# A change to a kernel

A Trainium2 kernel in Tile for eight cores. Each change is traced through the code before it is run; then its result is given, and at the end why.

## The inputs

From the reference program:

~~~python
kernel_name = 'mk_early_fusion_d1_tok_img1024_r4_8daf4b'
~~~

The reference program's inputs, by name, type and shape, before any split over the cores:

~~~text
x: bfloat16 [32, 3, 96, 96]
txt: bfloat16 [32, 32, 256]
L0_tok_ln1_g: bfloat16 [768]
L0_tok_ln1_b: bfloat16 [768]
L0_tok_W_proj: bfloat16 [768, 256]
L0_tok_b_proj: bfloat16 [256]
L0_tok_ln2_g: bfloat16 [256]
L0_tok_ln2_b: bfloat16 [256]
L0_tok_cls_token: bfloat16 [1, 1, 256]
L0_tok_pos_emb: bfloat16 [1, 37, 256]
L0_attn_q_w: bfloat16 [16, 64, 256]
L0_attn_q_b: bfloat16 [16, 1, 64]
L0_attn_k_w: bfloat16 [16, 64, 256]
L0_attn_k_b: bfloat16 [16, 1, 64]
L0_attn_v_w: bfloat16 [16, 64, 256]
L0_attn_v_b: bfloat16 [16, 1, 64]
L0_attn_l_w: bfloat16 [256, 1024]
L0_attn_l_b: bfloat16 [1, 256]
L0_ffn_w_g: bfloat16 [256, 8]
L0_ffn_c_fc: bfloat16 [8, 256, 1024]
L0_ffn_c_proj: bfloat16 [8, 1024, 256]
~~~

## The kernel

This version passes the check below.

~~~python
from contextlib import ExitStack
from concourse import bass, mybir
BF = mybir.dt.bfloat16
F32 = mybir.dt.float32
U32 = mybir.dt.uint32
ACT = mybir.ActivationFunctionType
ALU = mybir.AluOpType
AX = mybir.AxisListType
PSUM = bass.MemoryType.PSUM
D = 256
NI = 4
S = 69
H = 16
E = 8
C = 128
CAP = 690
EPS = 1e-5
GROUPS = [list(range(8))]
P = 128
T = 3
R = 92
def input_shard_spec():
    ax = ("core_a", "core_b", "hbm")
    return {"x": (ax, None, None, None), "txt": (ax, None, None)}
def kernel(tc, ins, outs):
    with ExitStack() as ctx:
        _body(tc, tc.nc, {k: t[:] for k, t in ins.items()}, outs[0][:], ctx)
def _body(tc, nc, ins, out, ctx):
    pid = nc.gpsimd.partition_id()
    cst = ctx.enter_context(tc.tile_pool(name="cst", bufs=1))
    wk = ctx.enter_context(tc.tile_pool(name="wk", bufs=3))
    ms = ctx.enter_context(ExitStack())
    pas = ctx.enter_context(ExitStack())
    pa = pas.enter_context(tc.tile_pool(name="pa", bufs=1))
    psA = ctx.enter_context(ExitStack())
    mm = psA.enter_context(tc.tile_pool(name="mm", bufs=2, space=PSUM))
    sgp = psA.enter_context(tc.tile_pool(name="sgp", bufs=3, space=PSUM))
    dmp = psA.enter_context(tc.tile_pool(name="dmp", bufs=1, space=PSUM))
    dmy = dmp.tile([P, 512], F32, name="dmy")
    def pair(shape=(P, 2, 512), dt=F32):
        return mm.tile(list(shape), dt, name="pp", tag="pp")
    def bank(shape=(P, 512), dt=F32):
        return sgp.tile(list(shape), dt, name="sg", tag="sg")
    ms.enter_context(tc.manual_schedule())
    sync, act, vec, pool, pe_ = nc.sync, nc.scalar, nc.vector, nc.gpsimd, nc.tensor
    xv = ins["x"].rearrange("b c (h p) v -> c b h (p v)", p=16)
    xs = pa.tile([72, 1536], BF, name="xs")
    for c, eng in enumerate((sync, act, pool)):
        eng.dma_start(out=xs[c * 24:(c + 1) * 24, :], in_=xv[c])
    wp = pa.tile([P, 2, 3, D], BF, name="wp")
    sync.dma_start(out=wp[:], in_=ins["L0_tok_W_proj"].rearrange("(a q c) e -> q a (c e)", a=2, c=3))
    g1 = pa.tile([P, 2, 3], BF, name="g1")
    b1 = pa.tile([P, 2, 3], BF, name="b1")
    act.dma_start(out=g1[:], in_=ins["L0_tok_ln1_g"].rearrange("(a q c) -> q a c", a=2, c=3))
    act.dma_start(out=b1[:], in_=ins["L0_tok_ln1_b"].rearrange("(a q c) -> q a c", a=2, c=3))
    act.preload_act_table_set("natural_log_exp_and_others")
    ones = cst.tile([P, P], BF, name="ones")
    vec.memset(ones[:], 1.0)
    zr = cst.tile([P, 512], BF, name="zr")
    vec.memset(zr[:], 0.0)
    ident = cst.tile([P, P], BF, name="ident")
    pool.memset(ident[:], 1.0)
    pool.affine_select(out=ident[:], in_=ident[:], pattern=[[-1, P]], compare_op=ALU.is_equal, fill=0.0, base=0, channel_multiplier=1)
    def warm(n):
        for _ in range(n):
            pe_.matmul(dmy[:], lhsT=ones[:], rhs=zr[:], start=True, stop=True)
    tr = pa.tile([66, 2, D], BF, name="tr")
    ta = pa.tile([66, 2, D], BF, name="ta")
    tv = ins["txt"].rearrange("(g a) j d -> a j g d", a=2)
    vec.memset(ta[:], 0.0)
    for a in range(2):
        sync.dma_start(out=tr[a * 33:a * 33 + 32], in_=tv[a])
        pool.dma_start(out=tr[a * 33 + 32:a * 33 + 33], in_=ins["L0_tok_cls_token"][0].unsqueeze(1).broadcast_to([1, 2, D]))
    for a in range(2):
        pool.dma_start(out=ta[a * 33 + 32:a * 33 + 33], in_=ins["L0_tok_pos_emb"][0, 0:1, :].unsqueeze(1).broadcast_to([1, 2, D]))
    pos = pa.tile([72, D], BF, name="pos")
    for a in range(2):
        pool.dma_start(out=pos[a * 36:(a + 1) * 36, :], in_=ins["L0_tok_pos_emb"][0, 1:37, :])
    def bload(name, src, p, n, eng):
        t = pa.tile([p, n], BF, name=name)
        eng.dma_start(out=t[:], in_=src.partition_broadcast(p))
        return t
    bp = pa.tile([1, D], BF, name="bp")
    act.dma_start(out=bp[:], in_=ins["L0_tok_b_proj"].unsqueeze(0))
    g2 = bload("g2", ins["L0_tok_ln2_g"], 72, D, act)
    b2 = bload("b2", ins["L0_tok_ln2_b"], 72, D, act)
    lb = bload("lb", ins["L0_attn_l_b"].rearrange("o d -> (o d)"), 72, D, sync)
    wqkv = []
    def wload(nm):
        t = pa.tile([P, 8, D], BF, name=f"w{nm}")
        sync.dma_start(out=t[:], in_=ins[f"L0_attn_{nm}_w"].rearrange("h p d -> (h p) d").rearrange("(m r) d -> r m d", r=P))
        wqkv.append(t)
    wload("q")
    wload("k")
    qb = pa.tile([P, 8], BF, name="qb")
    kb = pa.tile([P, 8], BF, name="kb")
    sync.dma_start(out=qb[:], in_=ins["L0_attn_q_b"].rearrange("(m a) o p -> (a o p) m", a=2))
    sync.dma_start(out=kb[:], in_=ins["L0_attn_k_b"].rearrange("(m a) o p -> (a o p) m", a=2))
    wload("v")
    vb = bload("vb", ins["L0_attn_v_b"].rearrange("h o p -> (h o p)"), P, 1024, sync)
    wl = pa.tile([P, 2, 1024], BF, name="wl")
    sync.dma_start(out=wl[:], in_=ins["L0_attn_l_w"].rearrange("(a r) f -> r a f", r=P))
    wg = cst.tile([P, 2, E], BF, name="wg")
    sync.dma_start(out=wg[:], in_=ins["L0_ffn_w_g"].rearrange("(k p) e -> p k e", p=P))
    w1 = []
    w2 = []
    def eload(e):
        a = cst.tile([P, 2, 1024], BF, name=f"w1_{e}")
        b = cst.tile([P, 8, D], BF, name=f"w2_{e}")
        sync.dma_start(out=a[:], in_=ins["L0_ffn_c_fc"][e].rearrange("(k p) f -> p k f", p=P))
        sync.dma_start(out=b[:], in_=ins["L0_ffn_c_proj"][e].rearrange("(f p) d -> p f d", p=P))
        w1.append(a)
        w2.append(b)
    def rsqrt(dst, var, eps=EPS):
        act.activation(out=dst, in_=var, func=ACT.Ln, bias=eps)
        act.activation(out=dst, in_=dst, func=ACT.Exp, scale=-0.5)
    xT = pa.tile([P, 2, NI, 96], BF, name="xT")
    kT = pa.tile([P, 8, NI, 96], BF, name="kT")
    vec.memset(xT[:, :, :, S:96], 0.0)
    vec.memset(kT[:, :, :, S:96], 0.0)
    warm(7)
    xp = pa.tile([P, 2, 3, NI, 36], BF, name="xp")
    xq = pa.tile([P, 2, 3, NI, 36], BF, name="xq")
    xr = [pa.tile([72, 6, 8, 16], BF, name=f"xr{a}") for a in range(2)]
    wpg = pa.tile([P, 2, 3, D + 2], BF, name="wpg")
    g1f = pa.tile([P, 2, 3], F32, name="g1f")
    bb = pa.tile([P, 6, 72], BF, name="bb")
    pool.memset(wpg[:, :, :, D:D + 1], 1.0)
    pool.tensor_copy(out=g1f[:], in_=g1[:])
    pool.tensor_copy(out=bb[:], in_=b1[:].rearrange("p a c -> p (a c)").unsqueeze(2).broadcast_to([P, 6, 72]))
    def wscale(j, eng):
        a, c = divmod(j, 3)
        if eng is act:
            act.mul(out=wpg[:, a, c, 0:D], in_=wp[:, a, c, :], mul=g1f[:, a, c:c + 1])
        else:
            eng.tensor_scalar(out=wpg[:, a, c, 0:D], in0=wp[:, a, c, :], scalar1=g1f[:, a, c:c + 1], scalar2=None, op0=ALU.mult)
    psx = [bank((P, 1024), BF) for a in range(2)]
    for a in range(2):
        vec.tensor_copy(out=xr[a][:], in_=xs[:, a * 768:(a + 1) * 768].rearrange("p (y w q) -> p w y q", y=8, w=6))
        for w in range(6):
            pe_.transpose(psx[a][:, w * 72:(w + 1) * 72], xr[a][:, w].rearrange("p y q -> p (y q)"), ident[:72, :72])
    for a in range(2):
        pv = psx[a][:, 0:432].rearrange("p (w z h) -> p z h w", h=6, z=12)
        vec.tensor_copy(out=xp[:, a].rearrange("p c b (h w) -> p (c b) h w", w=6), in_=pv)
    for j, eng in enumerate((vec, vec, vec, vec, act, act)):
        wscale(j, eng)
    for a in range(2):
        act.activation(out=xq[:, a], in_=xp[:, a], func=ACT.Square)
    h = [pa.tile([72, D], F32, name=f"h{j}") for j in range(4)]
    tps, sps = bank(), bank()
    zp = pair()
    zb = [zp[:, 0], zp[:, 1]]
    cols = lambda t, j, g: t[:, j // 3, j % 3, 2 * g:2 * g + 2, :].rearrange("p b s -> p (b s)")
    for j in range(6):
        pe_.matmul(tps[:72, 0:D], lhsT=bb[:, j, :], rhs=wp[:, j // 3, j % 3, :], start=(j == 0), stop=False)
    pe_.matmul(tps[:72, 0:D], lhsT=ones[0:1, :72], rhs=bp[:], start=False, stop=True)
    for j in range(6):
        pe_.matmul(sps[:72, 0:D], lhsT=ones[:, :72], rhs=wpg[:, j // 3, j % 3, 0:D], start=(j == 0), stop=(j == 5))
    sT = pa.tile([72, 2, D], F32, name="sT")
    act.copy(out=sT[:, 0, :], in_=sps[:72, 0:D])
    act.copy(out=sT[:, 1, :], in_=tps[:72, 0:D])
    for g in range(2):
        for j in range(6):
            pe_.matmul(zb[g][:72, 0:D + 1], lhsT=cols(xp, j, g), rhs=wpg[:, j // 3, j % 3, 0:D + 1], start=(j == 0), stop=(j == 5))
    sm = bank()
    for g in range(2):
        for j in range(6):
            pe_.matmul(sm[:72, g:g + 1], lhsT=cols(xq, j, g), rhs=ones[:, 0:1], start=(j == 0), stop=(j == 5))
    pb = pa.tile([72, D], F32, name="pb")
    ln = {}
    def stats(key, srcs, go=True):
        p, n = srcs[0].shape[0], len(srcs)
        st = wk.tile([R, n, 6], F32, name="st" + key)
        mv = wk.tile([R, n, 2], F32, name="mv" + key)
        rs = wk.tile([R, n], F32, name="rs" + key)
        for i, src in enumerate(srcs):
            vec.bn_stats(out=st[:p, i], in_=src)
        for i in range(n):
            vec.bn_aggr(out=mv[:p, i], in_=st[:p, i])
        ln[key] = mv, rs
        if go:
            rsqrt(rs[:p], mv[:p, :, 1])
    def norm(key, i, src, dst):
        p = src.shape[0]
        mv, rs = ln[key]
        vec.tensor_scalar(out=dst, in0=src, scalar1=mv[:p, i, 0:1], scalar2=rs[:p, i:i + 1], op0=ALU.subtract, op1=ALU.mult)
    xh = {}
    def xhat(j, key):
        n = (72, 66)[j % 2]
        xh[j] = wk.tile([72, D], BF, name="xh", bufs=4)
        norm(key, j // 2, h[j][:n], xh[j][:n])
    def xtrans(kind):
        n = (72, 66)[kind]
        ps = bank((P, 2, 512), BF)
        for g in range(2):
            for k in range(2):
                pe_.transpose(ps[:, g, k * 72:k * 72 + n], xh[2 * g + kind][:n, k * P:(k + 1) * P], ident[:n, :n])
        for g in range(2):
            dst = xT[:, :, 2 * g:2 * g + 2, :]
            src = ps[:, g, 0:144].rearrange("p (k x) -> p k x", k=2)[:, :, 0:n].rearrange("p k (a b) -> p k a b", a=2)
            if kind == 0:
                vec.tensor_copy(out=dst[:, :, :, 1:37], in_=src)
            else:
                vec.tensor_copy(out=dst[:, :, :, 37:69], in_=src[:, :, :, 0:32])
                vec.tensor_copy(out=dst[:, :, :, 0:1], in_=src[:, :, :, 32:33])
    for g in range(2):
        pool.tensor_tensor(out=h[2 * g + 1][:66], in0=tr[:, g, :], in1=ta[:, g, :], op=ALU.add)
    pool.tensor_tensor(out=pb[:], in0=pos[:], in1=b2[:], op=ALU.add)
    stats("t", [h[1][:66], h[3][:66]])
    nm = wk.tile([72, 2], F32, name="nm")
    va = wk.tile([72, 2], F32, name="va")
    r1 = wk.tile([72, 2], F32, name="r1")
    for g in range(2):
        vec.tensor_scalar(out=nm[:, g:g + 1], in0=zb[g][:72, D:D + 1], scalar1=-1.0 / 768, scalar2=None, op0=ALU.mult)
    z1 = [wk.tile([72, D], F32, name=f"z1_{g}", bufs=1) for g in range(2)]
    zc = [wk.tile([72, D], F32, name=f"zc_{g}", bufs=1) for g in range(2)]
    vec.tensor_tensor(out=va[:], in0=nm[:], in1=nm[:], op=ALU.mult)
    vec.scalar_tensor_tensor(out=zc[0][:], in0=sT[:, 0, :], scalar=nm[:, 0:1], in1=zb[0][:72, 0:D], op0=ALU.mult, op1=ALU.add)
    vec.scalar_tensor_tensor(out=va[:], in0=sm[:72, 0:2], scalar=1.0 / 768, in1=va[:], op0=ALU.mult, op1=ALU.subtract)
    vec.scalar_tensor_tensor(out=zc[1][:], in0=sT[:, 0, :], scalar=nm[:, 1:2], in1=zb[1][:72, 0:D], op0=ALU.mult, op1=ALU.add)
    vec.tensor_scalar(out=va[:], in0=va[:], scalar1=0.0, scalar2=EPS, op0=ALU.max, op1=ALU.add)
    rsqrt(r1[:], va[:], 0.0)
    wT = [pa.tile([P, 2, 1024], BF, name=f"wT{i}") for i in range(3)]
    wps = {}
    def wtrans(i):
        ps = pair((P, 2, 1024), BF)
        for k in range(2):
            wps[i, k] = ps[:, k]
            for m in range(8):
                pe_.transpose(wps[i, k][:, m * P:(m + 1) * P], wqkv[i][:, m, k * P:(k + 1) * P], ident[:])
    def wevac(i, k, copy):
        copy(out=wT[i][:, k, :], in_=wps[i, k])
    wtrans(0)
    wtrans(1)
    wevac(0, 0, act.copy)
    wevac(0, 1, act.copy)
    for g in range(2):
        vec.scalar_tensor_tensor(out=z1[g][:], in0=zc[g][:], scalar=r1[:, g:g + 1], in1=sT[:, 1, :], op0=ALU.mult, op1=ALU.add)
    stats("z", [z1[0][:], z1[1][:]])
    wtrans(2)
    wevac(1, 0, act.copy)
    wevac(1, 1, act.copy)
    warm(10)
    z2 = [wk.tile([72, D], F32, name=f"z2_{g}", bufs=1) for g in range(2)]
    for g in range(2):
        vec.scalar_tensor_tensor(out=z2[g][:], in0=z1[g][:], scalar=ln["z"][0][:72, g, 0:1], in1=g2[:], op0=ALU.subtract, op1=ALU.mult)
    for g in range(2):
        vec.scalar_tensor_tensor(out=h[2 * g][:], in0=z2[g][:], scalar=ln["z"][1][:72, g:g + 1], in1=pb[:], op0=ALU.mult, op1=ALU.add)
    stats("p", [h[0][:], h[2][:]])
    xhat(1, "t")
    xhat(3, "t")
    xhat(0, "p")
    xhat(2, "p")
    wevac(2, 0, act.copy)
    xtrans(1)
    warm(1)
    xtrans(0)
    warm(2)
    wevac(2, 1, act.copy)
    lT = pa.tile([P, 8, 2, P], BF, name="lT")
    def ltrans(k):
        ps = bank((P, 1024), BF)
        for m in range(8):
            pe_.transpose(ps[:, m * P:(m + 1) * P], wl[:, k, m * P:(m + 1) * P], ident[:])
        act.copy(out=lT[:, :, k, :], in_=ps[:].rearrange("p (m r) -> p m r", m=8))
    hlc = cst.tile([R, T, D], F32, name="hlc")
    def put(src, row):
        n, o = src.shape[0], 0
        while o < n:
            t, p = divmod(row + o, R)
            c = min(n - o, R - p)
            sync.dma_start(out=hlc[p:p + c, t, :], in_=src[o:o + c])
            o += c
    for e in range(4):
        eload(e)
    for j in (1, 3, 0, 2):
        n = (72, 66)[j % 2]
        hl = pa.tile([72, D], F32, name=f"hl{j}")
        pool.tensor_tensor(out=hl[:n], in0=h[j][:n], in1=lb[:n], op=ALU.add)
        for a in range(2):
            row = (j // 2 * 2 + a) * S
            if j % 2 == 0:
                put(hl[a * 36:(a + 1) * 36], row + 1)
            else:
                put(hl[a * 33:a * 33 + 32], row + 37)
                put(hl[a * 33 + 32:a * 33 + 33], row)
    qT = pa.tile([P, 8, NI, S], BF, name="qT")
    v, vz = {}, {}
    qb8 = pa.tile([P, 8], F32, name="qb8")
    kbf = pa.tile([P, 8], F32, name="kbf")
    pool.tensor_scalar(out=qb8[:], in0=qb[:], scalar1=0.125, scalar2=None, op0=ALU.mult)
    pool.tensor_copy(out=kbf[:], in_=kb[:])
    xTc = xT[:, :, :, 0:S]
    xTp = xT[:].rearrange("p k i s -> p k (i s)")
    def qk(m):
        for i in range(2):
            ps = bank()
            for k in range(2):
                pe_.matmul(ps[:, 0:NI * S], lhsT=wT[i][:, k, m * P:(m + 1) * P], rhs=xTc[:, k], start=(k == 0), stop=(k == 1))
            pv = ps[:, 0:NI * S].rearrange("p (i s) -> p i s", s=S)
            if i == 0:
                act.activation(out=qT[:, m], in_=pv, func=ACT.Identity, bias=qb8[:, m:m + 1], scale=0.125)
            else:
                vec.tensor_scalar(out=kT[:, m, :, 0:S], in0=pv, scalar1=kbf[:, m:m + 1], scalar2=None, op0=ALU.add)
    PIECES = (((0, 0, 32, 0), (0, 32, 32, 32), (0, 64, 32, 64), (1, 0, 32, 96)),
              ((1, 32, 64, 0), (2, 0, 64, 64)),
              ((2, 64, 32, 0), (3, 0, 32, 32), (3, 32, 32, 64), (3, 64, 32, 96)))
    VPARTS = (((0, 0, 69), (1, 96, 32)), ((1, 0, 37), (2, 64, 64)), ((2, 0, 5), (3, 32, 69)))
    for t in range(T):
        for i, p0, c in VPARTS[t]:
            if (t, i) != (0, 0):
                vz[t, i] = pa.tile([P, 1024], BF, name=f"vz{t}{i}")
                pool.memset(vz[t, i][:], 0.0)
    def vproj(t, g):
        if g == 0:
            v[t] = pa.tile([P, 1024], BF, name=f"v{t}")
        ps = bank()
        for k in range(2):
            pe_.matmul(ps[:], lhsT=xTp[:, k, t * P:(t + 1) * P], rhs=wT[2][:, k, g * 512:(g + 1) * 512], start=(k == 0), stop=(k == 1))
        act.copy(out=v[t][:, g * 512:(g + 1) * 512], in_=ps[:])
    def vcopy(t):
        vec.tensor_tensor(out=v[t][:], in0=v[t][:], in1=vb[:], op=ALU.add)
        for i, p0, c in VPARTS[t]:
            if (t, i) != (0, 0):
                sync.dma_start(out=vz[t, i][p0:p0 + c], in_=v[t][p0:p0 + c])
    cT = pa.tile([P, 8, NI * S], BF, name="cT")
    exs, en, sps_, mxs, sms = {}, {}, {}, {}, {}
    def fill(ps, n):
        for _ in range(n):
            pe_.matmul(ps, lhsT=ones[:], rhs=zr[:], start=True, stop=True)
    def scores(t, g, n=0):
        sp = pair()
        fill(sp[:, 0], n)
        sps_[t, g] = sp
        for a in range(4):
            m = g * 4 + a
            for (i, s0, n, p0) in PIECES[t]:
                for par in range(2):
                    r = slice(par * 64, par * 64 + 64)
                    pe_.matmul(sp[p0:p0 + n, par, a * S:(a + 1) * S], lhsT=kT[r, m, i, s0:s0 + n], rhs=qT[r, m, i, :], start=True, stop=True)
    def smax(t, g):
        spv = sps_[t, g][:, :, 0:4 * S].rearrange("p b (a q) -> p b a q", q=S)
        mx = wk.tile([P, 2, 4], F32, name="mx")
        vec.tensor_reduce(out=mx[:], in_=spv, axis=AX.X, op=ALU.max)
        mxs[t, g] = mx
    def sexp(t, g):
        spv, mx = sps_[t, g][:, :, 0:4 * S].rearrange("p b (a q) -> p b a q", q=S), mxs[t, g]
        sd = wk.tile([P, 2, 4, S], F32, name="sd", bufs=2)
        vec.tensor_tensor(out=sd[:], in0=spv, in1=mx[:].unsqueeze(3).broadcast_to([P, 2, 4, S]), op=ALU.subtract)
        exs[t, g] = wk.tile([P, 2, 4, S], BF, name="ex", bufs=6)
        act.activation(out=exs[t, g][:], in_=sd[:], func=ACT.Exp)
    def ssum(t, g):
        sm_ = wk.tile([P, 2, 4], F32, name="sum")
        vec.tensor_reduce(out=sm_[:], in_=exs[t, g][:], axis=AX.X, op=ALU.add)
        sms[t, g] = sm_
    def scale(t, g):
        sm_ = sms[t, g]
        rc = wk.tile([P, 2, 4], F32, name="rc")
        vec.reciprocal(out=rc[:], in_=sm_[:])
        eng = vec if (t, g) == (0, 1) else pool
        en[t, g] = wk.tile([P, 2, 4, S], BF, name="en", bufs=6)
        eng.tensor_tensor(out=en[t, g][:], in0=exs[t, g][:], in1=rc[:].unsqueeze(3).broadcast_to([P, 2, 4, S]), op=ALU.mult)
    def context(i, g, copy):
        ts = [t for t in range(T) if i in [q[0] for q in VPARTS[t]]]
        cp = bank()
        for a in range(4):
            for t in ts:
                for par in range(2):
                    c = (2 * a + par) * 64
                    src, n = (v[t], S) if (t, i) == (0, 0) else (vz[t, i], P)
                    pe_.matmul(cp[par * 64:par * 64 + 64, a * S:(a + 1) * S], lhsT=src[:n, g * 512 + c:g * 512 + c + 64], rhs=en[t, g][:n, par, a, :], start=(t == ts[0]), stop=(t == ts[-1]))
        copy(out=cT[:, g * 4:(g + 1) * 4, i * S:(i + 1) * S], in_=cp[:, 0:4 * S].rearrange("p (a s) -> p a s", s=S))
    iot8 = cst.tile([R, E], F32, name="iot8")
    pool.iota(iot8[:], pattern=[[1, E]], base=0, channel_multiplier=0, allow_small_or_imprecise_dtypes=True)
    tri = cst.tile([R, R], BF, name="tri")
    pool.memset(tri[:], 1.0)
    pool.affine_select(out=tri[:], in_=tri[:], pattern=[[1, R]], compare_op=ALU.is_gt, fill=0.0, base=0, channel_multiplier=-1)
    iot = cst.tile([R, C], BF, name="iot")
    pool.iota(iot[:], pattern=[[1, C]], base=1, channel_multiplier=0, allow_small_or_imprecise_dtypes=True)
    rm_all = cst.tile([R, 8, 8], F32, name="rm_all")
    pool.memset(rm_all[:], 1.0)
    pool.affine_select(out=rm_all[:], in_=rm_all[:], pattern=[[1, 8], [-1, 8]], compare_op=ALU.is_gt, fill=0.0, base=0, channel_multiplier=0)
    rmask = cst.tile([R, 8], F32, name="rmask")
    pool.tensor_copy(out=rmask[:], in_=rm_all[:, bass.ds(pid, 1), :].rearrange("p a b -> p (a b)"))
    h2 = cst.tile([R, T, D], F32, name="h2")
    x2 = cst.tile([R, T, D], BF, name="x2")
    top = cst.tile([R, T, 8], F32, name="top")
    tix = cst.tile([R, T, 8], U32, name="tix")
    mkb = cst.tile([R, T, 3, E], BF, name="mkb")
    lg = cst.tile([R, T, E], F32, name="lg")
    x2T, lp = {}, {}
    def post1(t):
        op = bank()
        for m in range(8):
            pe_.matmul(op[:R, 0:D], lhsT=cT[:, m, t * R:(t + 1) * R], rhs=lT[:, m, :, :].rearrange("p a b -> p (a b)"), start=(m == 0), stop=(m == 7))
        vec.tensor_tensor(out=h2[:, t], in0=op[:R, 0:D], in1=hlc[:, t, :], op=ALU.add)
        stats(f"f{t}", [h2[:, t]])
    def post2(t):
        norm(f"f{t}", 0, h2[:, t], x2[:, t])
        ps = bank((P, 1024), BF)
        for k in range(2):
            pe_.transpose(ps[:, k * R:(k + 1) * R], x2[:, t, k * P:(k + 1) * P], ident[:R, :R])
        x2T[t] = wk.tile([P, 2, R], BF, name="x2T")
        return ps
    def post3(t, ps):
        vec.tensor_copy(out=x2T[t][:].rearrange("p k r -> p (k r)"), in_=ps[:, 0:2 * R])
        lp[t] = bank()
        for k in range(2):
            pe_.matmul(lp[t][:R, 0:E], lhsT=x2T[t][:, k, :], rhs=wg[:, k, :], start=(k == 0), stop=(k == 1))
    def post4(t):
        vec.tensor_copy(out=lg[:, t], in_=lp[t][:R, 0:E])
    def post5(t):
        vec.max(out=top[:, t], in_=lg[:, t])
    def post6(t):
        vec.max_index(out=tix[:, t], in_max=top[:, t], in_values=lg[:, t])
    for m in range(4):
        qk(m)
    scores(2, 0, 2)
    smax(2, 0)
    qk(4)
    qk(5)
    scores(1, 0)
    vproj(2, 0)
    sexp(2, 0)
    smax(1, 0)
    vproj(2, 1)
    sexp(1, 0)
    qk(6)
    qk(7)
    scores(2, 1)
    smax(2, 1)
    ssum(2, 0)
    vproj(1, 0)
    sexp(2, 1)
    scale(2, 0)
    vcopy(2)
    vproj(1, 1)
    scores(1, 1)
    smax(1, 1)
    ssum(1, 0)
    vproj(0, 0)
    sexp(1, 1)
    scale(1, 0)
    vproj(0, 1)
    scores(0, 0)
    ltrans(0)
    smax(0, 0)
    vcopy(1)
    ssum(2, 1)
    sexp(0, 0)
    scale(2, 1)
    ltrans(1)
    scores(0, 1)
    warm(5)
    context(3, 0, act.copy)
    context(2, 0, act.copy)
    smax(0, 1)
    vcopy(0)
    for e in range(4, E):
        eload(e)
    ssum(1, 1)
    sexp(0, 1)
    scale(1, 1)
    warm(3)
    context(3, 1, act.copy)
    ssum(0, 0)
    scale(0, 0)
    warm(2)
    context(1, 0, act.copy)
    context(0, 0, act.copy)
    context(2, 1, act.copy)
    ssum(0, 1)
    scale(0, 1)
    context(1, 1, act.copy)
    context(0, 1, vec.tensor_copy)
    post1(2)
    post1(0)
    post1(1)
    warm(3)
    p = post2(2)
    post3(2, p)
    warm(1)
    p = post2(0)
    post4(2)
    post5(2)
    post3(0, p)
    warm(2)
    p = post2(1)
    post6(2)
    post4(0)
    post3(1, p)
    post5(0)
    post4(1)
    post6(0)
    post5(1)
    post6(1)
    vec.tensor_tensor(out=mkb[:, :, 0:2, :], in0=iot8[:].unsqueeze(1).unsqueeze(1).broadcast_to([R, T, 2, E]), in1=tix[:, :, 0:2].unsqueeze(3).broadcast_to([R, T, 2, E]), op=ALU.is_equal)
    vec.tensor_tensor(out=mkb[:, :, 2, :], in0=mkb[:, :, 0, :], in1=mkb[:, :, 1, :], op=ALU.add)
    warm(4)
    p2 = cst.tile([R, T, 2], F32, name="p2")
    pe = cst.tile([R, T], F32, name="pe")
    vec.tensor_tensor(out=pe[:], in0=top[:, :, 1], in1=top[:, :, 0], op=ALU.subtract)
    act.activation(out=pe[:], in_=pe[:], func=ACT.Exp)
    sl = cst.tile([R, T, E], F32, name="sl")
    rks = cst.tile([R, T, 2, E], F32, name="rks")
    rkb = bank()
    rk = rkb[:R, 0:T * 3 * E].rearrange("p (t a e) -> p t a e", t=T, a=3)
    for t in range(T):
        for b in range(t + 1):
            pe_.matmul(rk[:, t].rearrange("p a e -> p (a e)"), lhsT=(tri[:] if b == t else ones[:R, :R]), rhs=mkb[:, b].rearrange("p a e -> p (a e)"), start=(b == 0), stop=(b == t))
    vec.scalar_tensor_tensor(out=sl[:], in0=rk[:, :, 2, :], scalar=1.0, in1=mkb[:, :, 2, :], op0=ALU.add, op1=ALU.mult)
    act.copy(out=rks[:], in_=rk[:, :, 0:2, :])
    cn = bank()
    for b in range(T):
        pe_.matmul(cn[:, 0:2 * E], lhsT=ones[:R, :P], rhs=mkb[:, b, 0:2, :].rearrange("p a e -> p (a e)"), start=(b == 0), stop=(b == T - 1))
    cnt = cst.tile([P, 2 * E], F32, name="cnt")
    act.copy(out=cnt[:], in_=cn[:, 0:2 * E])
    warm(2)
    every = cst.tile([P, 8, 2 * E], F32, name="every")
    with tc.collective(replica_groups=GROUPS, shared_outs=[every[:]], sems=1) as cc:
        (recv,) = cc.sems
        inc = cc.remote_dma_broadcast_einops(every[:], cnt[:], remote_sem=recv, repeat="R p f -> S p R f")
        cc.wait_inc(recv, inc, acquire=[every[:]])
    psA.close()
    pas.close()
    ep = ctx.enter_context(tc.tile_pool(name="ep", bufs=3, reuse_waits="tile"))
    hp = ctx.enter_context(tc.tile_pool(name="hp", bufs=3, space=PSUM))
    yp = ctx.enter_context(tc.tile_pool(name="yp", bufs=4, space=PSUM))
    drm = ctx.enter_context(tc.tile_pool(name="drm", bufs=1, space=bass.MemoryType.DRAM))
    xsel, hss, cws = {}, {}, {}
    pts = {}
    def select(e):
        pt = ep.tile([R, T, C], BF, name="pt")
        for t in range(T):
            nc.vector.tensor_scalar(out=pt[:, t, :], in0=iot[:], scalar1=sl[:, t, e:e + 1], scalar2=None, op0=ALU.is_equal)
        pts[e] = pt
    def dispatch(e):
        pt = pts[e]
        dp = yp.tile([P, 2, C], F32, name="yps", tag="yps")
        for k in range(2):
            for t in range(T):
                nc.tensor.matmul(dp[:, k, :], lhsT=x2[:, t, k * P:(k + 1) * P], rhs=pt[:, t, :], start=(t == 0), stop=(t == T - 1))
        xsel[e] = ep.tile([P, 2, C], BF, name="xsel")
        nc.vector.tensor_copy(out=xsel[e][:], in_=dp[:])
    def up(e):
        hs = ep.tile([P, 8, C], BF, name="hs", bufs=E)
        for q in range(2):
            hps = hp.tile([P, 4, C], F32, name="hps")
            for f in range(4):
                for k in range(2):
                    nc.tensor.matmul(hps[:, f, :], lhsT=w1[e][:, k, (q * 4 + f) * P:(q * 4 + f + 1) * P], rhs=xsel[e][:, k, :], start=(k == 0), stop=(k == 1))
            nc.scalar.activation(out=hs[:, q * 4:q * 4 + 4, :], in_=hps[:], func=ACT.Gelu)
        hss[e] = hs
    def spread(name, src):
        tp = yp.tile([E * T, R], BF, name="yps", tag="yps")
        nc.tensor.transpose(tp[:], src, ident[:R, :R])
        row = ep.tile([E * T, R], BF, name=f"row{name}", bufs=1)
        nc.scalar.copy(out=row[:], in_=tp[:])
        dr = drm.tile([E * T, R], BF, name=f"dr{name}")
        nc.sync.dma_start(out=dr[:], in_=row[:])
        dst = ep.tile([C, E, T * R], BF, name=f"all{name}", bufs=1)
        nc.sync.dma_start(out=dst[:].rearrange("c e r -> c (e r)"), in_=dr[:].rearrange("a r -> (a r)").partition_broadcast(C))
        return dst
    sc = cst.tile([C, 1], F32, name="sc")
    nc.gpsimd.iota(sc[:], pattern=[[0, 1]], base=1, channel_multiplier=1, allow_small_or_imprecise_dtypes=True)
    slb = cst.tile([R, E, T], BF, name="slb")
    select(0)
    select(1)
    dispatch(0)
    nc.gpsimd.tensor_copy(out=slb[:].rearrange("p e t -> p t e"), in_=sl[:])
    dispatch(1)
    select(2)
    up(0)
    slr = spread("s", slb[:].rearrange("p e t -> p (e t)"))
    nc.vector.tensor_scalar(out=p2[:, :, 1], in0=pe[:], scalar1=1.0, scalar2=None, op0=ALU.add)
    nc.vector.reciprocal(out=p2[:, :, 0], in_=p2[:, :, 1])
    nc.vector.tensor_tensor(out=p2[:, :, 1], in0=p2[:, :, 0], in1=pe[:], op=ALU.mult)
    dispatch(2)
    up(1)
    pm = cst.tile([R, T, 2, E], F32, name="pm")
    nc.gpsimd.tensor_tensor(out=pm[:], in0=mkb[:, :, 0:2, :], in1=p2[:].unsqueeze(3).broadcast_to([R, T, 2, E]), op=ALU.mult)
    select(3)
    dispatch(3)
    select(4)
    up(2)
    evw = cst.tile([R, 8, 2 * E], F32, name="evw")
    off = cst.tile([R, 2, E], F32, name="off")
    tot = cst.tile([R, E], F32, name="tot")
    nc.gpsimd.tensor_tensor(out=evw[:], in0=every[:R], in1=rmask[:].unsqueeze(2).broadcast_to([R, 8, 2 * E]), op=ALU.mult)
    nc.vector.tensor_reduce(out=tot[:], in_=every[:R, :, 0:E].rearrange("p r f -> p f r"), axis=AX.X, op=ALU.add)
    dispatch(4)
    up(3)
    select(5)
    nc.vector.tensor_reduce(out=off[:].rearrange("p a e -> p (a e)"), in_=evw[:].rearrange("p r f -> p f r"), axis=AX.X, op=ALU.add)
    nc.vector.tensor_tensor(out=off[:, 1, :], in0=off[:, 1, :], in1=tot[:], op=ALU.add)
    dispatch(5)
    up(4)
    select(6)
    wt = cst.tile([R, T, 2, E], F32, name="wt")
    nc.vector.tensor_tensor(out=wt[:], in0=rks[:], in1=off[:].unsqueeze(1).broadcast_to([R, T, 2, E]), op=ALU.add)
    nc.vector.scalar_tensor_tensor(out=wt[:], in0=wt[:], scalar=float(CAP), in1=pm[:], op0=ALU.is_lt, op1=ALU.mult)
    wte = cst.tile([R, E, T], BF, name="wte")
    nc.vector.tensor_tensor(out=wte[:].rearrange("p e t -> p t e"), in0=wt[:, :, 0, :], in1=wt[:, :, 1, :], op=ALU.add)
    dispatch(6)
    up(5)
    select(7)
    wtr = spread("w", wte[:].rearrange("p e t -> p (e t)"))
    dispatch(7)
    up(6)
    up(E - 1)
    ys = []
    for e in range(E):
        cws[e] = ep.tile([C, T * R], BF, name="cw", bufs=E)
        nc.vector.tensor_scalar(out=cws[e][:], in0=slr[:, e, :], scalar1=sc[:, 0:1], scalar2=None, op0=ALU.is_equal)
        nc.gpsimd.tensor_tensor(out=cws[e][:], in0=cws[e][:], in1=wtr[:, e, :], op=ALU.mult)
        yps = yp.tile([C, D], F32, name="yps", tag="yps")
        for f in range(8):
            nc.tensor.matmul(yps[:], lhsT=hss[e][:, f, :], rhs=w2[e][:, f, :], start=(f == 0), stop=(f == 7))
        y = ep.tile([C, D], BF, name="y", bufs=E)
        nc.scalar.copy(out=y[:], in_=yps[:])
        ys.append(y)
    fin = cst.tile([R, T, D], BF, name="fin")
    gat = ep.tile([R, T, 8, D], BF, name="gat", bufs=1)
    ov = out.rearrange("b s d -> (b s) d").rearrange("(r t p) d -> p t r d", r=8, p=R)
    with tc.collective(replica_groups=GROUPS, shared_outs=[gat[:]], sems=T) as cc:
        inc = {}
        for t in range(T):
            acc = yp.tile([R, D], F32, name="yps", tag="yps")
            for e in range(E):
                nc.tensor.matmul(acc[:], lhsT=cws[e][:, t * R:(t + 1) * R], rhs=ys[e][:], start=(e == 0), stop=(e == E - 1))
            nc.vector.tensor_tensor(out=fin[:, t, :], in0=acc[:], in1=h2[:, t], op=ALU.add)
            inc[t] = cc.remote_dma_broadcast_einops(gat[:, t], fin[:, t, :], remote_sem=cc.sems[t], repeat="R p f -> S p R f")
        for t in range(T):
            cc.wait_inc(cc.sems[t], inc[t], acquire=[gat[:, t]])
            (nc.sync, nc.scalar)[t % 2].dma_start(out=ov[:, t], in_=gat[:, t])
    ms.close()
~~~

## The check

Each version is built for the chip and then run in the instruction-level simulator with its race detector on. The run must end, and the outputs must be finite and agree with the reference within bounds. A version can fail by a data race, a semaphore race, a deadlock, NaN or inf, wrong values, a read of memory that it has not written, or a refusal by the build. The simulator fills memory that was never written with NaN and refuses most reads of bytes that still belong to an earlier tile. Tile gives a tile its slot at its first write; tiles of one tag take their slots in the order in which the code first writes them, while other ready work may be reordered; a deadlock over slots is found when the kernel is built.

## Change 1, to the kernel above

~~~diff
--- before.py
+++ after.py
@@ -561,6 +561,27 @@
         dst = ep.tile([C, E, T * R], BF, name=f"all{name}", bufs=1)
         nc.sync.dma_start(out=dst[:].rearrange("c e r -> c (e r)"), in_=dr[:].rearrange("a r -> (a r)").partition_broadcast(C))
         return dst
+    def beyond():
+        tp = hp.tile([P, 2, T * R], BF, name="hps")
+        for t in range(T):
+            for k in range(2):
+                nc.tensor.transpose(tp[:, k, t * R:(t + 1) * R], x2[:, t, k * P:(k + 1) * P], ident[:R, :R])
+        xo = ep.tile([P, 2, T * R], BF, name="xo", bufs=1)
+        nc.vector.tensor_copy(out=xo[:], in_=tp[:])
+        wo = ep.tile([R, T, E], F32, name="wo", bufs=1)
+        nc.vector.scalar_tensor_tensor(out=wo[:], in0=sl[:], scalar=float(C), in1=wte[:].rearrange("p e t -> p t e"), op0=ALU.is_gt, op1=ALU.mult)
+        for e in range(E):
+            hs = ep.tile([P, 8, T * R], BF, name="hso", bufs=1)
+            for f in range(8):
+                hps = hp.tile([P, T * R], F32, name="hps")
+                for k in range(2):
+                    nc.tensor.matmul(hps[:], lhsT=w1[e][:, k, f * P:(f + 1) * P], rhs=xo[:, k, :], start=(k == 0), stop=(k == 1))
+                nc.scalar.activation(out=hs[:, f, :], in_=hps[:], func=ACT.Gelu)
+            for t in range(T):
+                yps = hp.tile([R, D], F32, name="hps")
+                for f in range(8):
+                    nc.tensor.matmul(yps[:], lhsT=hs[:, f, t * R:(t + 1) * R], rhs=w2[e][:, f, :], start=(f == 0), stop=(f == 7))
+                nc.vector.scalar_tensor_tensor(out=h2[:, t], in0=yps[:], scalar=wo[:, t, e:e + 1], in1=h2[:, t], op0=ALU.mult, op1=ALU.add)
     sc = cst.tile([C, 1], F32, name="sc")
     nc.gpsimd.iota(sc[:], pattern=[[0, 1]], base=1, channel_multiplier=1, allow_small_or_imprecise_dtypes=True)
     slb = cst.tile([R, E, T], BF, name="slb")
@@ -586,6 +607,12 @@
     evw = cst.tile([R, 8, 2 * E], F32, name="evw")
     off = cst.tile([R, 2, E], F32, name="off")
     tot = cst.tile([R, E], F32, name="tot")
+    both = cst.tile([1, E], F32, name="both")
+    nc.gpsimd.tensor_tensor(out=both[:], in0=cnt[0:1, 0:E], in1=cnt[0:1, E:2 * E], op=ALU.add)
+    most = cst.tile([1, 1], F32, name="most")
+    nc.vector.tensor_reduce(out=most[:], in_=both[:], axis=AX.X, op=ALU.max)
+    mosti = cst.tile([1, 1], mybir.dt.int32, name="mosti")
+    nc.gpsimd.tensor_copy(out=mosti[:], in_=most[:])
     nc.gpsimd.tensor_tensor(out=evw[:], in0=every[:R], in1=rmask[:].unsqueeze(2).broadcast_to([R, 8, 2 * E]), op=ALU.mult)
     nc.vector.tensor_reduce(out=tot[:], in_=every[:R, :, 0:E].rearrange("p r f -> p f r"), axis=AX.X, op=ALU.add)
     dispatch(4)
@@ -607,6 +634,7 @@
     wtr = spread("w", wte[:].rearrange("p e t -> p (e t)"))
     dispatch(7)
     up(6)
+    most_n = nc.values_load(mosti[0:1, 0:1], engines=(mybir.EngineType.PE, mybir.EngineType.Activation, mybir.EngineType.DVE), min_val=0, max_val=T * R)
     up(E - 1)
     ys = []
     for e in range(E):
@@ -623,12 +651,15 @@
     gat = ep.tile([R, T, 8, D], BF, name="gat", bufs=1)
     ov = out.rearrange("b s d -> (b s) d").rearrange("(r t p) d -> p t r d", r=8, p=R)
     with tc.collective(replica_groups=GROUPS, shared_outs=[gat[:]], sems=T) as cc:
-        inc = {}
+        inc, acc = {}, {}
         for t in range(T):
-            acc = yp.tile([R, D], F32, name="yps", tag="yps")
+            acc[t] = yp.tile([R, D], F32, name="yps", tag="yps")
             for e in range(E):
-                nc.tensor.matmul(acc[:], lhsT=cws[e][:, t * R:(t + 1) * R], rhs=ys[e][:], start=(e == 0), stop=(e == E - 1))
-            nc.vector.tensor_tensor(out=fin[:, t, :], in0=acc[:], in1=h2[:, t], op=ALU.add)
+                nc.tensor.matmul(acc[t][:], lhsT=cws[e][:, t * R:(t + 1) * R], rhs=ys[e][:], start=(e == 0), stop=(e == E - 1))
+        with tc.If(most_n > C):
+            beyond()
+        for t in range(T):
+            nc.vector.tensor_tensor(out=fin[:, t, :], in0=acc[t][:], in1=h2[:, t], op=ALU.add)
             inc[t] = cc.remote_dma_broadcast_einops(gat[:, t], fin[:, t, :], remote_sem=cc.sems[t], repeat="R p f -> S p R f")
         for t in range(T):
             cc.wait_inc(cc.sems[t], inc[t], acquire=[gat[:, t]])
~~~

### Trace

1. The diff, in order.
   - `beyond()` is new. It uses PSUM tag `hps` of `hp`, and `ep` tags `xo`, `wo` and `hso` (one buffer each). It reads `x2`, `sl`, `wte`, `w1` and `w2`, and it updates `h2`.
   - `both`, `most` and `mosti` are new `cst` tiles. They are made on GpSimd, VectorE and GpSimd from `cnt`.
   - `most_n = nc.values_load(...)` loads a register on PE, Activation and DVE.
   - The last collective keeps `acc[0..2]` (tag `yps`) live together. It runs `tc.If(most_n > C): beyond()`, and then adds and broadcasts `fin`.

2. Count tiles. `cnt` is written whole by `act.copy(out=cnt[:], in_=cn[:, 0:2 * E])`, shape [128, 16], before the first collective. `both` reads partition 0, columns 0:8 and 8:16, all in SBUF, so GpSimd is legal. The broadcast only reads `cnt`, so the two reads do not conflict. `most` reduces [1, 8] along the free axis, which VectorE can do. `mosti` converts one integral fp32 value to int32, and it is written in full before the load.

3. Is the bound on the value right? A token's two choices are distinct experts, since `tix[:, :, 0:2]` holds two indices. One expert can therefore get at most 3*92 = 276 tokens, and `max_val=T * R` is 276. The minimum is 0. The value stays within its bounds.

4. Does every engine that branches hold the register? In `beyond()` the issuers are `nc.tensor.transpose`, `nc.tensor.matmul`, `nc.scalar.activation`, `nc.vector.tensor_copy` and `nc.vector.scalar_tensor_tensor`. That is PE, Activation and DVE, exactly the three in `engines=`. There is no DMA and no GpSimd instruction in the block. The load on each engine depends on GpSimd's write of `mosti`, a tile dependency that Tile tracks. Whether the builder wants the value on further engines is not printed.

5. PSUM space. `hp` has three banks under `hps`, and `yp` has four under `yps`: 7 of 8. The new `hps` tiles are [128, 2, 276] bf16 = 1104 bytes, [128, 276] fp32 = 1104 bytes and [92, 256] fp32 = 1024 bytes. All are below the existing 2048. Does `tp` or `yps` form a separate tag by its variable name? `eload` makes all of its `w1` tiles through one variable `a` with `bufs=1` and keeps them alive, so the tag follows `name=`. All three kinds share `hps`, and no bank is added.

6. Slots of `yps`. The expert loop uses one tile per expert, each freed after `nc.scalar.copy(out=y[:], in_=yps[:])`. Then `acc[0]`, `acc[1]` and `acc[2]` are written before any is read by DVE, so three of four slots are held. `beyond()` takes no `yps`. Could the four slots jam? The third accumulator needs only the older `yps` tiles released, and those depend on earlier ACT copies. No cycle forms.

7. Slots of `hps` inside the block. The first is `tp`, freed by the copy to `xo`. Then for e=0 there are 8 up tiles, each freed by its Gelu, and 3 down tiles, each freed by DVE's update. A middle trip, e=4, repeats this. The last trip, e=7, ends with t=2. Each tile is written and consumed before the fourth after it needs the slot. `hso` has one buffer: the Gelu writes of e=1 wait for the 24 matmuls that read it for e=0. Those matmuls wait only on Gelu of e=0 and on free banks. The chain runs forward.

8. Shapes and alignment. The transpose takes [92, 128] with `ident[:R, :R]` to [128, 92] bf16. Its starts are k*552 + t*184 bytes: 0, 184, 368, 552, 736, 920, all multiples of 4, with 92 elements, an even count. The Trainium skill's PSUM page warns that transposes of 2-byte elements write in pairs as aligned words, and these runs satisfy that. The up matmul contracts 128 with 276 output columns, and the down matmul gives [92, 256]. Both fit one bank.

9. Accumulation bits. The skill says a first matmul clears bits over its whole bank in the quadrants written. Each `hps` and `acc` tile holds one open group at a time in its own bank. The six transposes accumulate nothing, so clearing harms no data.

10. Operands of VectorE. `wo` reads `sl` fp32 and `wte` through a permuted view [92, 3, 8], all SBUF, start partition 0. The `h2` update reads one PSUM tensor, one SBUF tensor and a [92, 1] fp32 scalar, within the one-PSUM-input limit. `wte` is bound and written before `beyond()` is called.

11. Values if the branch is taken. `select` matches `iot` 1..128, so `sl > 128` marks exactly the assignments left out of the dispatched path. `wte` already carries the capacity mask and the weight. `x2` is the same expert input. The added term is thus the missing contribution, with none counted twice. If not taken, `h2` is unchanged.

12. Does the branch break the order of `h2` or `fin`? The update and the later add are both on DVE, and Tile tracks the pair through `h2`. The broadcast follows `fin[:, t, :]`. Cores may branch differently, but the block contains no remote write or collective wait, so peers only wait longer. `ident`, `x2`, `w1` and `w2` live in `cst`, which is still open. `pas` held none of them.

13. SBUF grows by 1104 + 96 + 4416 bytes in `ep` and a few small tiles in `cst`. `ep` opens after `pas.close()`, so this growth is small.

14. Weighing. The riskiest new access is the conditional read-modify-write of `h2` followed by `in1=h2[:, t]`. It closes by tile dependencies on one engine. What remains open is how the builder treats `tc.If` inside manual scheduling and an open collective. The printed lines show no fault there, so a pass is forecast.

Verdict before the run: it passes the check (chance of passing: 69 in 100).

### Result

The version passed the check.

## Why change 1 passed

A near version deadlocked:

~~~text
concourse.bass_interp.DeadlockException: Deadlock detected!
Tile yps_1603 (needed by I-1602, BassTileConditionalBlock from kernel.py::659) is waiting for a slot of tag 'yps' (without tag= or offset=, a tile's tag is its name) of pool 'yp' (bufs=4); only 3 of that tag's slots are held (by yps_1575, yps_1584, yps_1593), but this control-flow block can't start until as many are free as its body uses.
If the tiles on a line above must be live at the same time, raise bufs= for their tag or give some of them another tag.
Core 0, ins I-2118, InstTensorTensor from kernel.py::662 deadlocked waiting for instruction I-2097, InstTensorScalarPtr from kernel.py::584 to complete in instruction I-2118
[cut]
~~~

From that version to this one:

~~~diff
--- before.py
+++ after.py
@@ -563,5 +563,5 @@
         return dst
     def beyond():
-        tp = yp.tile([P, 2, T * R], BF, name="yps", tag="yps")
+        tp = hp.tile([P, 2, T * R], BF, name="hps")
         for t in range(T):
             for k in range(2):
@@ -579,5 +579,5 @@
                 nc.scalar.activation(out=hs[:, f, :], in_=hps[:], func=ACT.Gelu)
             for t in range(T):
-                yps = yp.tile([R, D], F32, name="yps", tag="yps")
+                yps = hp.tile([R, D], F32, name="hps")
                 for f in range(8):
                     nc.tensor.matmul(yps[:], lhsT=hs[:, f, t * R:(t + 1) * R], rhs=w2[e][:, f, :], start=(f == 0), stop=(f == 7))
~~~

The place most likely to break is the pool and tag that `beyond()` draws its PSUM tiles from, because three accumulators stay live across the `tc.If`. Each `acc[t]` is a `yps` tile of `yp` (bufs=4), written before the block and read after it by `in0=acc[t][:]`.

The near version took `tp` and the down-projection tiles from `yps` too. Its message counts three slots held, by `yps_1575`, `yps_1584` and `yps_1593`, likely the three accumulators. It gives the deciding rule: a "control-flow block can't start until as many are free as its body uses". One of four slots was free and the body wanted more, likely all four, since it names 25 such tiles (1 + 8*3). The accumulators are released only by the adds after the block, so neither side could move.

`tp = hp.tile([P, 2, T * R], BF, name="hps")` and `yps = hp.tile([R, D], F32, name="hps")` keep the body off `yps`. All three `hps` slots can be free when the block starts: their last earlier users are the second Gelu of `up(6)` and the two of `up(E - 1)`, which wait on nothing inside or after the block. The differing lines are only these two, which ties the message to them.

On a chip. No chip run of this version is shown, and a pass in the simulator leaves that open.

The trace in hindsight. The forecast was right. Steps 6 and 7 decided it: "`beyond()` takes no `yps`" is the separation the near version lacked. Neither states the block's entry rule; step 7 tests `hps` tile by tile inside the block, whereas the message asks for free slots before the block starts. That is met, so the reason given is partial.

One detail of step 7 is off by one: `hp` has three `hps` slots, so it is the third tile after a given one, not the fourth, that needs its slot; the forward chain still holds. Recounted: 276 tokens, 1104 and 1024 bytes, 7 of 8 banks, 24 matmuls per `hso` all hold. Step 4 leaves unprinted whether more engines need the register, and step 14 how `tc.If` behaves under manual scheduling; the pass settles both for the build and simulator. Whether any core's count exceeded `C`, so that the arm ran, is not shown; its values may be not run.

To carry over. When a conditional block is put between the write and the read of live tiles, check that the new tiles of its body draw on no pool tag those tiles hold, or that enough of that tag's slots stay free, since by the message the block starts only once as many slots of the tag are free as its body uses for them.
